# A change to a kernel

A Trainium2 kernel in raw Bass. Each change is traced through the code before it is run; then its result is given, and at the end why.

## The inputs

The reference program's inputs, by name, type and shape:

~~~text
x: float32 [6250, 96]
src: int32 [200000]
dst: int32 [200000]
edge_attr_96: float32 [200000, 96]
L0_gnn_W: float32 [96, 96]
L0_gnn_att_src: float32 [96]
L0_gnn_att_dst: float32 [96]
L0_gnn_bias: float32 [96]
L1_gnn_W_pre: float32 [96, 96]
L1_gnn_b_pre: float32 [96]
L1_gnn_W1: float32 [96, 96]
L1_gnn_b1: float32 [96]
L1_gnn_W2: float32 [96, 96]
L1_gnn_b2: float32 [96]
~~~

## The kernel

This version passes the check below. Parts that the changes do not touch are left out, as marked.

~~~python
from contextlib import ExitStack
import concourse.bass as bass
from concourse import mybir
FP32 = mybir.dt.float32
INT32 = mybir.dt.int32
INT16 = mybir.dt.int16
BF16 = mybir.dt.bfloat16
ALU = mybir.AluOpType
ACT = mybir.ActivationFunctionType
AX = mybir.AxisListType
P = 128
TILES = 8
SLOTS = 5
RING = 3
WIN = 72
SLIM = 40
# ... lines 17 to 19 left out
SLOPE = 0.2
EPS = 1e-5
CB = 4
BOOKED = 5
PART = 7
ROW3, ROW3_PITCH = 214, 216
HOTS = 2
def gnn(nc, x, src, dst, edge_attr, w0, att_src, att_dst, bias0, w_pre, b_pre, w1, b1, w2, b2, out):
    N, D = x.shape
    E = src.shape[0]
    GE = P * TILES
    GROUPS = -(-E // GE)
    ROUNDS = (GROUPS - 1) // SLOTS
# ... lines 33 to 39 stand in the diff
    CHUNKS = -(-N // CN)
    LAST_N = N - (CHUNKS - 1) * CN
    assert LAST_N <= P and CHUNKS % RING == 1
    FULL = N // P
    NP = CHUNKS * CN
    assert NP >= N + WIN
    SLIM_G = SLIM_ROUNDS * SLOTS
    TG = GROUPS - SLIM_G
    TAB_G = (SLIM_G, TG)
    EVEN = TG // 16 * 16
    assert SLIM_G <= TG <= P and 1 < SLIM_ROUNDS < ROUNDS and EVEN < TG - 1
    MB = 3
    MN = MB * P
    MCHUNKS = -(-(FULL + 1 - CB) // MB)
    REST_B = FULL + 1 - MCHUNKS * MB
    assert 1 <= REST_B <= CB
    LAST_P = (N - FULL * P) // 16 * 16
    assert 0 < LAST_P < N - FULL * P
    STORED = 16 * (MCHUNKS + 3 + (REST_B > 1))
    DUE = 16
    assert MCHUNKS < DUE
    MAXW = -(-(N - 1) // SLIM)
    BITS = N.bit_length()
    ctx = ExitStack()
    with ctx:
        def sb(name, shape, dt=FP32):
            return ctx.enter_context(nc.sbuf_tensor(name, shape, dt))
        def sem(name):
            return ctx.enter_context(nc.semaphore(name))
# ... lines 69 to 71 left out
        table1 = nc.dram_tensor("table1", (N, D), FP32, kind="Internal").ap()
        iota = sb("iota", [P, NP], mybir.dt.int16)
        node = sb("node", [P, 2 * NP])
        adst, peak = node[:, 0:NP], node[:, NP:2 * NP]
        acc = sb("acc", [D1, NP])
        x1 = sb("x1", [P, NP // P, D2])
# ... lines 78 to 83 left out
        onehot = sb("onehot", [P, SLOTS, TILES * WIN])
        other = sb("other", [P, TILES * WIN])
        score = sb("score", [P, TILES * WIN])
        top = sb("top", [P, WIN])
# ... lines 88 to 113 left out
        xs = sb("xs", [P, 1, CB * D])
        hot = sb("hot", [P, HOTS, PART, 3 * ROW3], BF16)
# ... lines 116 to 122 left out
        rowt = sb("rowt", [P, 1, CB * D])
# ... lines 124 to 150 left out
        due_tab = sb("due_tab", [1, ROUNDS + 1], INT32)
# ... lines 152 to 168 left out
        pair = ctx.enter_context(nc.psum_tensor("pair", [P, 2, 512], FP32))
        bank = [ctx.enter_context(nc.psum_tensor(f"bank{i}", [P, 512], FP32)) if i not in (3, 4) else pair[:, i - 3, :]
# ... lines 171 to 204 left out
        m_x1 = sem("m_x1")
# ... lines 206 to 209 left out
        m_g = sem("m_g")
        m_st = sem("m_st")
# ... lines 212 to 220 left out
        f_o = sem("f_o")
        f_st = sem("f_st")
        f_v = sem("f_v")
        class Edge:
            def __init__(self, n):
# ... lines 226 to 231 left out
                self.acc = sem(f"e{n}_acc")
                self.v = sem(f"e{n}_v")
        class Top:
            def __init__(self, n):
                self.top = sem(f"{n}_top")
# ... lines 237 to 240 left out
                self.score = sem(f"{n}_score")
                self.slope = sem(f"{n}_slope")
                self.given = sem(f"{n}_given")
                self.shift = sem(f"{n}_shift")
# ... lines 245 to 247 left out
        h_zero = sem("h_zero")
# ... lines 249 to 253 left out
        g_src = sem("g_src")
        g_go = sem("g_go")
        g_src16 = sem("g_src16")
# ... lines 257 to 259 left out
        e0, e1 = Edge(0), Edge(1)
        t0, tx = Top("t0"), Top("tx")
        x0_acc, x1_acc = sem("x0_acc"), sem("x1_acc")
        x0_v, x1_v = sem("x0_v"), sem("x1_v")
        e0_far = sem("e0_far")
        e0_part = sem("e0_part")
        e0_score = sem("e0_score")
        e1_hot, e1_msg, x1_hot = sem("e1_hot"), sem("e1_msg"), sem("x1_hot")
        e1_fed = sem("e1_fed")
# ... lines 269 to 276 stand in the diff
        p_since = bank[7][0:1, 0:2 * MCHUNKS]
        p_acc1, px_acc1 = bank[6][0:D, MN:MN + WIN], bank[6][0:D, 0:WIN]
        p_got = [bank[i][:, 0:3 * D] for i in (0, 1, 2, 5, 7)]
        p_attr = pair.rearrange("p h n -> p (h n)")[:, 0:TILES * D]
        p_dst1 = pair.rearrange("p h n -> p (h n)")[:, TILES * D:TILES * D + TILES]
        assert SLOTS <= 5 and MN + WIN <= 512
        def place0(u, it):
            return rows_next[:, u, :] if second(it) else rows[:, u, :]
        def rows0(u, it):
# ... lines 286 to 299 stand in the diff
            return bass.ds(c * CN, CN)
        def first(it):
            return isinstance(it, int) and it == 0
        def second(it):
            return isinstance(it, int) and it == 1
        def x_here(eng, c):
            for i, (a, b) in enumerate(parts):
                if a <= c < b:
                    eng.wait_ge(s_x[i], 16)
            if c == CHUNKS - 1:
                eng.wait_ge(s_x[-1], 16)
        def groups(eng, body, after_round=None, alone=0):
            def one(it, w, then):
                for u in range(SLOTS):
                    body(it * SLOTS + u, it, u, (w,) * (SLOTS - u) + (then,) * (u + 1))
# ... lines 315 to 318 left out
            with eng.Fori(alone, SLIM_ROUNDS - 1) as it:
                one(it, SLIM, SLIM)
            one(SLIM_ROUNDS - 1, SLIM, WIN)
            with eng.Fori(SLIM_ROUNDS, ROUNDS - 1) as it:
                one(it, WIN, WIN)
            one(ROUNDS - 1, WIN, WIN)
            return body(LAST, ROUNDS, 0, (WIN,))
# ... lines 326 to 333 stand in the diff
                n_reg, chunk_reg = due_regs[eng]
                eng.reg_alu(n_reg, packed, DUE - 1, ALU.bitwise_and)
                eng.reg_alu(chunk_reg, packed, DUE.bit_length() - 1, ALU.logical_shift_right)
# ... lines 337 to 344 stand in the diff
        def every_chunk(*stages):
            for t in range(-max(lead for lead, _ in stages), CHUNKS):
                for lead, body in stages:
                    c = t + lead
                    if 0 <= c < CHUNKS:
                        body(c, c % RING, c // RING)
        def gathered(g, it):
            return 16 * (TILES * it + (LAST_T if g is LAST else TILES))
        def booked(it, u):
            return u < BOOKED and it is not ROUNDS and not first(it)
# ... lines 355 to 370 left out
        class Steps:
            def __init__(self, eng, s, base, most):
                self.eng, self.s, self.base, self.n, self.most = eng, s, base, 0, most
            def step(self, ins):
                self.n += 1
                assert self.n <= self.most
                ins.then_inc(self.s, 1)
            def wait(self, n=None):
                self.eng.wait_ge(self.s, self.base + (n or self.n))
            def link(self, ins):
                self.step(ins)
                self.wait()
            def done(self):
                assert self.n == self.most
        block = ctx.enter_context(nc.Block())
        @block.sync
        def _(sp):
# ... lines 388 to 399 left out
            sp.dma_start(x1[0:LAST_N, (CHUNKS - 1) * CB, 0:D], x[(CHUNKS - 1) * CN:N, :]).then_inc(s_x[-1], 16)
            for u in range(SLOTS):
                indices(dst_i, dst, u, e0.dst[u])
            for u in range(SLOTS):
                sp.wait_ge(e0.src[u], 16)
                sp.dma_start(src_next[:, u, :],
                             src[(SLOTS + u) * GE:(SLOTS + u + 1) * GE].rearrange("(p j) -> p j", j=TILES))\
                    .then_inc(e0.src[u], 16)
# ... lines 408 to 417 left out
            def store_table():
                with sp.Fori(0, CHUNKS - 1) as c:
                    sp.wait_ge(a_row, c + 1)
                    sp.dma_start(table0[bass.ds(c * CN, CN), :].rearrange("(b p) d -> p b d", p=P),
                                 x1[:, bass.ds(c * CB, CB), :]).then_inc(a_st, 16)
                sp.wait_ge(a_row, CHUNKS)
                sp.dma_start(table0[(CHUNKS - 1) * CN:N, :], x1[0:LAST_N, (CHUNKS - 1) * CB, :]).then_inc(a_st, 16)
            def load_edges(e, attrs):
                def body(g, it, u, ws):
# ... lines 427 to 444 left out
            def load_booked(g, u):
                cut = P * (TILES - 1)
                sp.wait_ge(e1.free, g + 1)
                sp.dma_start(src_i[:, u, 0:TILES - 1], src[bass.ds(g * GE, cut)].rearrange("(p j) -> p j", j=TILES - 1))\
                    .then_inc(e1.src[u], 16)
                sp.dma_start(dst_i[:, u, 0:TILES - 1], dst[bass.ds(g * GE, cut)].rearrange("(p j) -> p j", j=TILES - 1))\
                    .then_inc(e1.dst[u], 16)
                sp.dma_start(dst_i[:, u, TILES - 1:TILES], dst[bass.ds(g * GE + cut, P)].rearrange("(p j) -> p j", j=1))\
                    .then_inc(e1.dst[u], 16)
                sp.dma_start(attr[:, u, 0:(TILES - 1) * D],
                             edge_attr[bass.ds(g * GE, cut), :].rearrange("(p j) d -> p (j d)", j=TILES - 1))\
                    .then_inc(e1.attr[u], 16)
                sp.dma_start(attr[:, u, (TILES - 1) * D:TILES * D], edge_attr[bass.ds(g * GE + cut, P), :])\
                    .then_inc(e1.attr[u], 16)
            def load_booked_src(it):
                sp.wait_ge(g_src16, it + 1)
                for k in range(BOOKED):
                    at = ((it + (it is not ROUNDS - 1)) * SLOTS + k) * GE + P * (TILES - 1)
# ... lines 463 to 468 stand in the diff
                landed = h_in[min(c, ERA - 2)]
                sp.dma_start(h32[:, a:full, :], table1[a * P:full * P, :].rearrange("(a p) d -> p a d", p=P))\
                    .then_inc(landed, 16)
                if full < b:
                    sp.dma_start(h32[0:N - FULL * P, FULL, :], table1[FULL * P:N, :]).then_inc(landed, 16)
            plain = load_edges(e1, True)
            def load1(g, it, u, ws):
                if booked(it, u):
                    load_booked(g, u)
                else:
# ... lines 479 to 493 stand in the diff
            pool.wait_ge(s_const, 1)
            pool.affine_select(out=ident[:, :], in_=ident[:, :], compare_op=ALU.not_equal, fill=1.0,
                               base=0, pattern=[[-1, P]], channel_multiplier=1).then_inc(s_const, 1)
            pool.iota(group_no[:, :], pattern=[[SLIM_G, 2]], base=1, channel_multiplier=1)
            pool.iota(chunk_end[:, :], pattern=[[MN, MCHUNKS]], base=MN, channel_multiplier=0)
            pool.iota(steps_i[:, 0, :], pattern=[[SLIM, MAXW]], base=SLIM, channel_multiplier=0)
            pool.iota(steps_i[:, 1, :], pattern=[[WIN, MAXW]], base=WIN, channel_multiplier=0).then_inc(s_const, 1)
# ... lines 501 to 503 left out
            def gather(e, table, width):
                def body(g, it, u, ws):
                    if g is LAST:
                        pool.wait_ge(s_last, 16)
                        pool.wait_ge(e.free, LAST + 1)
# ... lines 509 to 537 left out
            pool.wait_ge(m_st, STORED)
            groups(pool, gather(e1, table1, D), alone=1)
        @block.scalar
        def _(act):
# ... lines 542 to 551 left out
            act.dma_start(dsts[TG - 1:TG, 1, tail:GE].rearrange("p (a b) -> p a b", b=rep),
                          dst[E - rep:E].rearrange("(p a b) -> p a b", p=1, a=1)
                          .broadcast_to([1, (GE - tail) // rep, rep])).then_inc(s_dsts, 16)
# ... lines 555 to 557 left out
            def turned(c, u, r):
                act.wait_ge(a_t, c + 1)
                act.activation(acc[0:D, columns(c)], bank[6][0:D, :], ACT.Copy).then_inc(a_tc, 1)
            def columns0(c, u, r):
                act.wait_ge(a_col, c + 1)
                act.activation(adst[:, columns(c)], bank[u][:, :], ACT.Copy)
                act.activation(zcol[:, u, :], bank[3 + u][:, :], ACT.Copy, scale=SLOPE).then_inc(a_colc, 1)
# ... lines 565 to 567 left out
            def away(g, it, u, w):
                first = act.value_load(win_tab[0:1, 0, bass.ds(g, 1)], min_val=0, max_val=(MAXW + 1) << BITS)
                act.reg_alu(act_lo[u], first, (1 << BITS) - 1, ALU.bitwise_and)
                lo = act.snap(act_lo[u], min_val=0, max_val=N - 1)
# ... lines 572 to 578 stand in the diff
            def given(g, it, u, w):
                lo = act.snap(act_lo[u], min_val=0, max_val=N - 1)
                act.wait_ge(t0.shift, g + 1)
                act.activation(p_dst[:, 0:w], adst[:, bass.ds(lo, w)], ACT.Copy)
                if first(it):
                    act.wait_ge(e0_score, g + 1)
                else:
                    act.wait_ge(e0.rows[u], gathered(g, it))
                act.activation(p_src, rows0(u, it)[:, :, D1], ACT.Copy).then_inc(t0.given, 1)
            def weights(g, it, u, ws):
                w = ws[0]
# ... lines 590 to 596 stand in the diff
                    if u < SLOTS - 1:
                        given(g + 1, it, u + 1, ws[1])
                    else:
# ... lines 600 to 606 stand in the diff
                    with act.Fori(0, further) as k:
                        act.wait_ge(tx.score, before + k + 1)
                        act.activation(fade_x[:, 0:w], drop[:, 0:w], ACT.Exp)
                        act.activation(onehot_x[:, 0:TILES * w], score[:, 0:TILES * w], ACT.Exp).then_inc(tx.w, 1)
                if u == SLOTS - 1 and it is not ROUNDS - 1:
                    away(g + 2, it + 1, 1, ws[2])
# ... lines 613 to 615 left out
            def middle(c, blocks=MB):
                table_for(ACT.Tanh, 0)
                act.wait_ge(m_rden, c + 1)
                for b in range(blocks):
                    last = act.activation(rowu[:, 0, b * D:(b + 1) * D], p_node[:, b * D1:b * D1 + D], ACT.Tanh,
                                          scale=rden[:, 0, b:b + 1])
                last.then_inc(m_th, 1)
# ... lines 623 to 628 stand in the diff
                act.activation(acc[0:D, nodes(c, blocks)], colw[0:D, 0, 0:blocks * P], ACT.Copy).then_inc(m_acc, 1)
                table_for(ACT.Gelu, 2)
                act.wait_ge(m_h, c + 1)
                act.wait_ge(m_st, 16 * (c + 1))
# ... lines 633 to 639 stand in the diff
                                  by_block(rowt[:, 0, :])[:, 0:MB, :]).then_inc(stored, 16)
                    return
                full = blocks - 1
# ... lines 643 to 651 stand in the diff
            act.sem_inc(t0.shift, 1)
            away(0, 0, 0, SLIM)
            act.wait_ge(a_peak, CHUNKS + RING)
            given(0, 0, 0, SLIM)
            away(1, 0, 1, SLIM)
            def middle_due(it):
                due(act, it, middle)
                table_for(ACT.Exp, 3)
            groups(act, weights, middle_due, alone=2)
            rest(act, middle)
            def final(c, blocks=MB):
# ... lines 663 to 670 left out
                act.wait_ge(f_st, 16 * (c + 1))
                act.wait_ge(f_var, c + 2)
                act.activation(var[:, 1, 0:blocks], var[:, 0, 0:blocks], ACT.Sqrt).then_inc(f_dev, 1)
                act.wait_ge(f_o, c + 1)
                store(out, c, blocks, f_st)
            def feed(g, it, u):
                act.wait_ge(e1_msg, g + 1)
                act.wait_ge(e1.dst[u], loaded1(it, u))
                act.activation(p_dst1, dst_i[:, u, :], ACT.Copy)
                act.wait_ge(e1.attr[u], loaded1(it, u))
                act.activation(p_attr, attr[:, u, :], ACT.Copy).then_inc(e1_fed, 1)
# ... lines 682 to 687 left out
            def ahead(g, it, u, ws):
                if first(it):
                    if u == 0:
                        shorten_src(it)
                    for c in MARKED[u]:
                        act.wait_ge(h_in[min(c, ERA - 2)], 16 if c < ERA - 2 else 48)
                        act.activation(tab[:, piece(c), 0, :], h32[:, piece(c), :], ACT.Copy).then_inc(h_hi, 1)
                        act.wait_ge(h_rest, c + 1)
                        act.activation(tab[:, piece(c), 1, :], h32[:, piece(c), :], ACT.Copy).then_inc(h_mid, 1)
                if g is not LAST:
                    feed(g + 1, it + (u + 1) // SLOTS, (u + 1) % SLOTS)
            def final_due(it):
                due(act, it, final)
                if fetching(it):
# ... lines 702 to 707 stand in the diff
            act.wait_ge(f_st, STORED)
        @block.tensor
        def _(pe):
            pe.wait_ge(s_w0, 16 * 3)
# ... lines 712 to 731 left out
            def lines(c, u, r):
# ... lines 733 to 741 left out
                if c == AT_WINDOWS + 1:
                    pe.wait_ge(s_begun, 1)
                    pe.matmul(p_since, begun_col[:, :], ident[0:2 * MCHUNKS, 0:2 * MCHUNKS], start=True, stop=True)\
# ... lines 745 to 747 left out
            pe.matmul(p_acc0, zeros[:, 0:D1], zeros[:, 0:WIN], start=True, stop=True).then_inc(e0.acc, 1)
            pe.wait_ge(s_tab, 2)
            def spread_top(t, n, w):
                pe.wait_ge(t.top, n)
# ... lines 752 to 761 stand in the diff
                further = pe.value_load(win_tab[0:1, 1, bass.ds(g, 1)], min_val=0, max_val=MAXW)
                with pe.If(further > 0):
                    before = pe.value_load(win_tab[0:1, 2, bass.ds(g, 1)], min_val=0, max_val=GROUPS * MAXW)
                    with pe.Fori(0, further) as k:
                        spread_top(tx, before + k + 1, w)
                        pe.wait_ge(tx.w, before + k + 1)
                        window_sum(px_acc0, onehot_x[:, :], it, u, range(TILES), w).then_inc(x0_acc, 1)
# ... lines 769 to 779 stand in the diff
                for b in range(blocks):
                    last = pe.matmul(p_node[:, b * D1:(b + 1) * D1], colv[:, 0, b * P:(b + 1) * P], w0x[:, :],
                                     start=True, stop=True)
                last.then_inc(m_t, 1)
                pe.wait_ge(m_x1, c + 1)
                for b in range(blocks):
                    last = pe.transpose(p_node2[0:D, b * P:(b + 1) * P], xs[:, 0, b * D:(b + 1) * D], ident[:, :])
# ... lines 787 to 791 left out
                last.then_inc(m_h, 1)
            pe.wait_ge(s_w, 16 * 7)
            spread_top(t0, 1, SLIM)
            groups(pe, attend, alone=2)
# ... lines 796 to 805 stand in the diff
                if first(it):
                    pe.wait_ge(h_tab, c + 1)
                if c == 0:
                    pe.wait_ge(g_out, it * 2 + 1)
                for i, a in enumerate(range(PIECE[c], PIECE[c + 1])):
                    for t in range(BOOKED):
                        last = pe.matmul(p_got[t], hot[:, c % HOTS, i, t * P:(t + 1) * P],
                                         tab[:, a, :, :].rearrange("p k d -> p (k d)"), start=a == 0, stop=a == NB - 1)
                last.then_inc(g_done, 1)
            def final(c, blocks=MB):
                pe.wait_ge(f_var, c + 1)
                pe.matmul(p_node[0:D, 0:blocks * P], w1s[:, :], acc[0:D, nodes(c, blocks)], start=True, stop=True)\
# ... lines 818 to 824 left out
                                        ident[0:D, 0:D])
                last.then_inc(f_t, 1)
            def gather_sum(g, it, u, ws):
                w = ws[0]
# ... lines 829 to 835 stand in the diff
                    with pe.Fori(0, further) as k:
                        pe.wait_ge(x1_hot, before + k + 1)
                        window1(px_acc1, onehot_x[:, :], u, x1_acc, w)
                if u == SLOTS - 1:
                    due(pe, it, final)
                if fetching(it):
# ... lines 842 to 849 stand in the diff
            v.sem_inc(e1.free, SLOTS - 1)
            v.sem_inc(a_peak, RING)
            v.memset(x1[:, N // P:NP // P, 0:D], 0.0).then_inc(s_fill, 1)
            v.memset(x1[:, :, D:D1], 1.0)
# ... lines 854 to 859 left out
            v.memset(top[:, :], 0.0)
# ... lines 861 to 878 left out
            def rows_made(c, u, r):
                x_here(v, c)
                chunk = x1[:, bass.ds(c * CB, CB), :]
                v.tensor_tensor(by_block(rowu[:, u, :]), chunk[:, :, 0:D],
                                w0src[:, None, :].broadcast_to([P, CB, D]), ALU.mult).then_inc(a_v, 1)
                v.wait_ge(a_v, c + 1)
                v.tensor_reduce(chunk[:, :, D1], by_block(rowu[:, u, :]), AX.X, ALU.add).then_inc(a_row, 1)
            spare = attr[:, 3, :].rearrange("p (j d) -> p j d", j=TILES)
            def score_column(u):
                v.wait_ge(e0.rows[u], 16 * TILES)
# ... lines 889 to 891 left out
                v.tensor_reduce(rows0(u, 0)[:, :, D1], spare, AX.X, ALU.add).then_inc(e0_score, 1)
            def spans():
# ... lines 894 to 896 left out
                v.tensor_reduce(high[:, :], dsts[:, :, :], AX.X, ALU.max).then_inc(s_v, 1)
                v.wait_ge(s_v, 1)
                v.tensor_tensor(high[:, :], high[:, :], low[:, :], ALU.subtract).then_inc(s_v, 1)
# ... lines 900 to 902 left out
                v.tensor_tensor(begun[:, :, :], low[:, None, :].broadcast_to([TG, MCHUNKS, 2]),
                                chunk_end[:, :, None].broadcast_to([TG, MCHUNKS, 2]), ALU.is_lt).then_inc(s_v, 1)
# ... lines 905 to 907 left out
                v.tensor_reduce(extra[:, :], more[:, :, :], AX.X, ALU.add).then_inc(s_tab0, 1)
# ... lines 909 to 914 left out
            def windows_made():
# ... lines 916 to 921 left out
                v.tensor_tensor_scan(upto[:, :], run[:, :], line[:, 1, :], 0.0, ALU.mult, ALU.add).then_inc(s_v, 1)
                v.wait_ge(s_v, 5)
                v.tensor_tensor(win_tab[:, 2, 0:GROUPS], upto[:, :], line[:, 1, :], ALU.subtract).then_inc(s_tab, 1)
            def due_made():
                v.wait_ge(s_since, 1)
                v.wait_ge(s_const, 4)
                v.tensor_reduce(since[:, :], p_since.rearrange("p (c k) -> p c k", k=2), AX.X, ALU.max).then_inc(s_v, 1)
# ... lines 929 to 935 left out
                v.tensor_reduce(ready_n[:, 1:ROUNDS + 1], ready[:, :, :], AX.X, ALU.add).then_inc(s_v, 1)
                v.wait_ge(s_v, 8)
                v.scalar_tensor_tensor(due_tab[:, :], ready_n[:, 0:ROUNDS + 1], DUE - 1.0, ready_n[:, 1:ROUNDS + 2],
                                       ALU.mult, ALU.add).then_inc(s_tab, 1)
# ... lines 940 to 961 left out
            def window(u, name):
                if u == 0:
                    windows["before"] = v.snap(prev_reg, min_val=0, max_val=N - 1)
                    windows["now"] = v.snap(now_reg, min_val=0, max_val=(MAXW + 1) << BITS)
# ... lines 966 to 969 left out
                lo = v.snap(lo_reg, True, min_val=0, max_val=N - 1)
                further = v.snap(further_reg, True, min_val=0, max_val=MAXW)
                return lo, further, windows["before"]
            def scores(st, lo, it, u, w):
                st.link(v.tensor_tensor(wide(other, w), over_window(dst_i[:, u, :], w),
# ... lines 975 to 982 stand in the diff
            def top_node(st, t, n, w):
                v.wait_ge(t.topt, n)
                st.link(v.tensor_reduce(top_col[0:w, :], p_top[0:w, :], AX.X, ALU.max))
                v.tensor_scalar(top_diag[0:w, 0:w], ident[0:w, 0:w], top_col[0:w, 0:1], None, ALU.mult)\
                    .then_inc(t.diag, 1)
            def candidate(st, t, n, here, w):
                v.wait_ge(t.topb, n)
                st.link(v.tensor_tensor(cand[:, 0:w], p_topb[:, 0:w], adst[:, here], ALU.add))
                st.link(v.scalar_tensor_tensor(cand[:, 0:w], cand[:, 0:w], SLOPE, cand[:, 0:w], ALU.mult, ALU.max))
            STEPS0 = 8
            STEPSX = 11
            def attend(g, it, u, ws):
                w = ws[0]
                lo, further, prev = window(u, "0_" + named(it, u, ws))
                st = Steps(v, e0.v, g * STEPS0, STEPS0)
# ... lines 998 to 1014 stand in the diff
                st.step(v.tensor_tensor(drop[:, 0:w], peak[0:D1, here], newp[0:D1, 0:w], ALU.subtract))
                before_here = bass.ds(prev, w)
                st.link(v.tensor_tensor(acc[:, before_here], acc[:, before_here], fade[:, (u - 1) % SLOTS, 0:w], ALU.mult))
# ... lines 1018 to 1024 stand in the diff
                with v.If(further > 0):
                    before = v.value_load(win_tab[0:1, 2, bass.ds(g, 1)], min_val=0, max_val=GROUPS * MAXW)
                    v.reg_mov(at_reg, lo)
                    with v.Fori(0, further) as k:
                        v.wait_ge(t0.w, g + 2)
# ... lines 1030 to 1051 stand in the diff
                if g is not LAST:
                    set_window(lo, after, (u + 1) % SLOTS)
                return lo
            def normed(st, y, blocks, made, rooted, n, to, given):
                for b in range(blocks):
                    last = v.bn_stats(bst[:, b, :], y[:, b, :])
                st.link(last)
# ... lines 1059 to 1061 left out
                st.link(last)
                here = slice(0, blocks)
                v.tensor_scalar(var[:, 0, here], mv[:, 0, :].rearrange("p (b k) -> p b k", k=2)[:, here, 1], EPS, None,
                                ALU.add).then_inc(made, 1)
# ... lines 1066 to 1076 left out
            def middle(c, blocks=MB):
                st = Steps(v, m_v, c * 8, 8)
                v.tensor_copy(colv[:, 0, 0:blocks * P], acc[:, nodes(c, blocks)]).then_inc(m_col, 1)
                v.wait_ge(m_t, c + 1)
                st.link(v.tensor_scalar(den[:, 0, 0:blocks], by_block(p_node[:, :], D1)[:, 0:blocks, D], 1e-16, None,
                                        ALU.add))
                v.reciprocal(rden[:, 0, 0:blocks], den[:, 0, 0:blocks]).then_inc(m_rden, 1)
                v.wait_ge(m_th, c + 1)
                y = by_block(rowu[:, 0, :])[:, 0:blocks, :]
                st.link(v.tensor_tensor(y, y, x1[:, bass.ds(c * MB, blocks), 0:D], ALU.add))
                normed(st, y, blocks, m_var, m_dev, c + 1, by_block(xs[:, 0, :]), m_x1)
                st.done()
            def middle_due(it):
                v.wait_ge(e0.free, it * SLOTS + 2 * SLOTS - 1)
# ... lines 1091 to 1104 stand in the diff
            v.sem_inc(f_var, 1)
            v.tensor_copy(key[:, :], key_i[:, :])
            def marks(it, c):
                if c == 0:
                    v.wait_ge(g_src16, it + 2)
                if not first(it) or c >= HOTS:
                    v.wait_ge(g_done, it * ERA + c - HOTS + 2)
                for i, a in enumerate(range(PIECE[c], PIECE[c + 1])):
                    last = v.tensor_scalar(hot[:, c % HOTS, i, :].rearrange("p (r e) -> p r e", r=3),
                                           src16[:, :, 0:ROW3], key[:, a:a + 1], None, ALU.is_equal)
                last.then_inc(g_hot, 1)
            def split_and_mark(it, c):
                v.wait_ge(h_hi, c + 1)
                v.tensor_tensor(h32[:, piece(c), :], h32[:, piece(c), :], tab[:, piece(c), 0, :], ALU.subtract).then_inc(h_rest, 1)
                marks(it, c)
                v.wait_ge(h_mid, c + 1)
                v.tensor_tensor(tab[:, piece(c), 2, :], h32[:, piece(c), :], tab[:, piece(c), 1, :], ALU.subtract).then_inc(h_tab, 1)
# ... lines 1122 to 1126 left out
            def marked(g, it, u, lo, w):
                v.wait_ge(e1_fed, g + 1)
                v.tensor_tensor(wide(onehot[:, u, :], w), over_window(p_dst1, w),
                                over_tiles(iota[:, bass.ds(lo, w)], w), ALU.is_equal).then_inc(e1_hot, 1)
            def multiplied(it, u, tiles):
                v.wait_ge(e1.rows[u], gathered1(it, u))
                return v.tensor_tensor(rows[:, u, 0:tiles * D], rows[:, u, 0:tiles * D], p_attr[:, 0:tiles * D], ALU.mult)
# ... lines 1134 to 1137 left out
            def added(g, prev, w):
                v.wait_ge(e1.acc, g + 1)
                here = bass.ds(prev, w)
                v.tensor_tensor(acc[0:D, here], acc[0:D, here], p_acc1[:, 0:w], ALU.add).then_inc(e1.free, 1)
            def message(g, it, u, ws):
                w = ws[0]
                lo, further, prev = window(u, "1_" + named(it, u, ws))
                if booked(it, u) and u == 0:
# ... lines 1146 to 1148 left out
                    taken(it, range(1))
                    multiplied_fetched(it, u).then_inc(e1_msg, 1)
                    taken(it, range(1, BOOKED))
                else:
# ... lines 1153 to 1159 stand in the diff
                    before = v.value_load(win_tab[0:1, 2, bass.ds(g, 1)], min_val=0, max_val=GROUPS * MAXW)
                    v.reg_mov(at_reg, lo)
                    with v.Fori(0, further) as k:
                        v.reg_add(at_reg, at_reg, w)
                        at = v.snap(at_reg, min_val=0, max_val=N - 1)
                        v.tensor_tensor(wide(onehot_x, w), over_window(dst_i[:, u, :], w),
                                        over_tiles(iota[:, bass.ds(at, w)], w), ALU.is_equal).then_inc(x1_hot, 1)
                        v.wait_ge(x1_acc, before + k + 1)
                        v.wait_ge(e1.free, g + SLOTS)
                        v.tensor_tensor(acc[0:D, bass.ds(at, w)], acc[0:D, bass.ds(at, w)], px_acc1[:, 0:w], ALU.add)\
                            .then_inc(x1_v, 1)
                        v.wait_ge(x1_v, before + k + 1)
# ... lines 1172 to 1185 left out
            def final(c, blocks=MB):
                st = Steps(v, f_v, c * 7, 7)
                v.wait_ge(f_g2, c + 1)
                v.tensor_tensor(colv[0:D, 0, 0:blocks * P], colv[0:D, 0, 0:blocks * P], acc[0:D, nodes(c, blocks)],
                                ALU.add).then_inc(f_s, 1)
                v.wait_ge(f_t, c + 1)
                y = by_block(rowu[:, 0, :])[:, 0:blocks, :]
                st.link(v.tensor_tensor(y, by_block(p_node[:, :])[:, 0:blocks, :], x1[:, bass.ds(c * MB, blocks), 0:D],
                                        ALU.add))
                normed(st, y, blocks, f_var, f_dev, c + 1, by_block(rowt[:, 0, :]), f_o)
                v.wait_ge(f_o, c + 1)
                st.done()
            def final_due(it):
                v.wait_ge(e1.free, it * SLOTS + 2 * SLOTS - 1)
# ... lines 1200 to 1211 stand in the diff
    import numpy as _np
    import concourse.bacc as _bacc
    from concourse import mybir as _mybir
    from concourse.bass_utils import run_bass_kernel_spmd as _run
# ... lines 1216 to 1226 left out
~~~

## The check

Each version is built for the chip and then run in the instruction-level simulator with its race detector on. The run must end, and the outputs must be finite and agree with the reference within bounds. A version can fail by a data race, a semaphore race, a deadlock, NaN or inf, wrong values, a read of memory that it has not written, or a refusal by the build. The simulator fills memory that was never written with NaN and refuses most reads of bytes that still belong to an earlier tile.

## Change 1, to the kernel above

~~~diff
--- before.py
+++ after.py
@@ -33,7 +33,7 @@
     LAST = GROUPS - 1
     LAST_E = E - LAST * GE
     LAST_T = next(t for t in range(1, TILES + 1) if LAST_E % t == 0 and LAST_E // t <= P)
-    assert LAST == ROUNDS * SLOTS
+    assert LAST == ROUNDS * SLOTS and LAST_T == TILES // 2
     D1 = D + 1
     D2 = D + 2
     CN = CB * P
@@ -269,8 +269,8 @@
         p_top, p_topb, p_newp = bank[0][0:WIN, 0:P], bank[1][:, 0:WIN], bank[1][:, P:P + WIN]
         p_acc0, px_acc0 = bank[2][0:D1, 0:WIN], bank[2][0:D1, P:P + WIN]
         p_src, p_dst = bank[5][:, 0:TILES], bank[5][:, P:P + WIN]
-        def p_slope(w):
-            return pair[:, :, 0:TILES // 2 * w].rearrange("p h (j n) -> p h j n", n=w)
+        def p_slope(w, n=TILES):
+            return pair[:, 0:n // (TILES // 2), 0:TILES // 2 * w].rearrange("p h (j n) -> p h j n", n=w)
         p_node, p_node2 = bank[6], bank[7]
         p_line = bank[7][0:1, 0:2 * GROUPS]
         p_begun = bank[7][0:2 * MCHUNKS, 2 * GROUPS:2 * GROUPS + TG]
@@ -286,14 +286,16 @@
             return place0(u, it).rearrange("p (j d) -> p j d", j=TILES)
         def rows1(u):
             return rows[:, u, 0:TILES * D].rearrange("p (j d) -> p j d", j=TILES)
-        def wide(t, w):
-            return t[:, 0:TILES * w].rearrange("p (j n) -> p j n", j=TILES)
-        def over_tiles(t, w):
-            return t[:, None, :].broadcast_to([P, TILES, w])
-        def over_window(t, w):
-            return t[:, :, None].broadcast_to([P, TILES, w])
-        def by_half(t, w):
-            return t[:, 0:TILES * w].rearrange("p (h j n) -> p h j n", h=2, n=w)
+        def tiles_of(g):
+            return LAST_T if g is LAST else TILES
+        def wide(t, w, n=TILES):
+            return t[:, 0:n * w].rearrange("p (j n) -> p j n", j=n)
+        def over_tiles(t, w, n=TILES):
+            return t[:, None, :].broadcast_to([P, n, w])
+        def over_window(t, w, n=TILES):
+            return t[:, 0:n, None].broadcast_to([P, n, w])
+        def by_half(t, w, n=TILES):
+            return t[:, 0:n * w].rearrange("p (h j n) -> p h j n", j=TILES // 2, n=w)
         def by_block(t, w=D):
             return t[:, 0:CB * w].rearrange("p (b d) -> p b d", d=w)
         def columns(c):
@@ -326,8 +328,11 @@
         def named(it, u, ws):
             return f"{u}_{ws[0]}_{isinstance(it, int)}_{it is ROUNDS}_{first(it)}_{second(it)}"
         due_regs = {}
-        def due(eng, k, body):
-            packed = eng.value_load(due_tab[0:1, bass.ds(k, 1)], min_val=0, max_val=(MCHUNKS + 1) * DUE)
+        def due_chunks(eng, k):
+            return eng.value_load(due_tab[0:1, bass.ds(k, 1)], min_val=0, max_val=(MCHUNKS + 1) * DUE)
+        def due(eng, k, body, packed=None):
+            if packed is None:
+                packed = due_chunks(eng, k)
             with eng.If((packed & (DUE - 1)) > 0):
                 if eng not in due_regs:
                     due_regs[eng] = eng.alloc_register("due"), eng.alloc_register("chunk")
@@ -337,8 +342,8 @@
                 with eng.Fori(0, eng.snap(n_reg, min_val=0, max_val=MCHUNKS)):
                     body(eng.snap(chunk_reg, min_val=0, max_val=MCHUNKS - 1))
                     eng.reg_add(chunk_reg, chunk_reg, 1)
-        def rest(eng, body):
-            due(eng, ROUNDS, body)
+        def rest(eng, body, packed=None):
+            due(eng, ROUNDS, body, packed)
             body(MCHUNKS, REST_B)
         def nodes(c, blocks):
             return bass.ds(c * MN, blocks * P)
@@ -463,6 +468,10 @@
                     sp.dma_start(src_all[:, k * P:(k + 1) * P],
                                  src[bass.ds(at, P)].rearrange("(p e) -> p e", p=1).broadcast_to([P, P]))\
                         .then_inc(g_src, 16)
+            def store_end(dram, stored):
+                for a, b in ((0, LAST_P), (LAST_P, N - FULL * P)):
+                    sp.dma_start(dram[FULL * P + a:FULL * P + b, :], by_block(rowt[:, 0, :])[a:b, REST_B - 1, :])\
+                        .then_inc(stored, 16)
             def load_table(c):
                 a, b = PIECE[c], PIECE[c + 1]
                 full = min(b, FULL)
@@ -479,15 +488,20 @@
                     plain(g, it, u, ws)
                 if u == 0 and it is not ROUNDS:
                     load_booked_src(it)
+                if first(it) and u == SLOTS - 2:
+                    sp.wait_ge(m_g, MCHUNKS + 1)
+                    store_end(table1, m_st)
                 if first(it) and u == SLOTS - 1:
+                    sp.wait_ge(h_zero, 1)
                     sp.wait_ge(m_st, STORED)
                     for c in range(ERA):
                         load_table(c)
             store_table()
             groups(sp, load_edges(e0, False), alone=2)
             sp.wait_ge(e0.free, GROUPS + SLOTS)
-            sp.wait_ge(h_zero, 1)
             groups(sp, load1, alone=1)
+            sp.wait_ge(f_o, MCHUNKS + 1)
+            store_end(out, f_st)
         @block.gpsimd
         def _(pool):
             pool.memset(ident[:, :], 0.0).then_inc(s_const, 1)
@@ -572,7 +586,7 @@
                 act.wait_ge(e0.dst[u], 16 * (it + 1))
                 act.activation(far_dst[:, u, :], dst_i[:, u, :], ACT.Copy, scale=-FAR).then_inc(e0_far, 1)
                 act.wait_ge(e0_far, g + 1)
-                for j in range(TILES):
+                for j in range(tiles_of(g)):
                     last = act.activation(wide(onehot[:, u, :], w)[:, j, :], iota[:, bass.ds(lo, w)], ACT.Square,
                                           scale=FAR, bias=far_dst[:, u, j:j + 1])
                 last.then_inc(t0.away, 1)
@@ -590,7 +604,7 @@
                 if g is not LAST and u > 0:
                     away(g + 1, it + (u + 1) // SLOTS, (u + 1) % SLOTS, ws[1])
                 act.wait_ge(t0.shift, g + 2)
-                act.activation(p_slope(w), by_half(score[:, :], w), ACT.Copy, scale=SLOPE).then_inc(t0.slope, 1)
+                act.activation(p_slope(w, tiles_of(g)), by_half(score[:, :], w, tiles_of(g)), ACT.Copy, scale=SLOPE).then_inc(t0.slope, 1)
                 act.wait_ge(t0.newp, g + 1)
                 act.activation(p_newp[:, 0:w], newp[:, 0:w], ACT.Copy).then_inc(t0.newpb, 1)
                 if g is not LAST:
@@ -600,7 +614,7 @@
                         given(g + 1, it + 1, 0, ws[1])
                 act.wait_ge(t0.score, g + 1)
                 act.activation(fade[:, u, 0:w], drop[:, 0:w], ACT.Exp)
-                act.activation(onehot[:, u, 0:TILES * w], score[:, 0:TILES * w], ACT.Exp).then_inc(t0.w, 1)
+                act.activation(onehot[:, u, 0:tiles_of(g) * w], score[:, 0:tiles_of(g) * w], ACT.Exp).then_inc(t0.w, 1)
                 further = act.value_load(win_tab[0:1, 1, bass.ds(g, 1)], min_val=0, max_val=MAXW)
                 with act.If(further > 0):
                     before = act.value_load(win_tab[0:1, 2, bass.ds(g, 1)], min_val=0, max_val=GROUPS * MAXW)
@@ -623,6 +637,8 @@
                 table_for(ACT.Sqrt, 1)
                 act.wait_ge(m_var, c + 1)
                 act.activation(var[:, 1, 0:blocks], var[:, 0, 0:blocks], ACT.Sqrt).then_inc(m_dev, 1)
+                act.wait_ge(m_x1, c + 1)
+                act.activation(x1[:, bass.ds(c * MB, blocks), 0:D], by_block(xs[:, 0, :])[:, 0:blocks, :], ACT.Copy)
                 act.wait_ge(m_x1t, c + 1)
                 act.activation(colw[0:D, 0, 0:blocks * P], p_node2[0:D, 0:blocks * P], ACT.Copy).then_inc(m_colw, 1)
                 act.wait_ge(m_colw, c + 1)
@@ -633,7 +649,6 @@
                 act.activation(rowt[:, 0, 0:blocks * D], p_node2[:, 0:blocks * D], ACT.Gelu).then_inc(m_g, 1)
                 act.wait_ge(m_g, c + 1)
                 store(table1, c, blocks, m_st)
-                act.activation(x1[:, bass.ds(c * MB, blocks), 0:D], by_block(xs[:, 0, :])[:, 0:blocks, :], ACT.Copy)
             def store(dram, c, blocks, stored):
                 if c is not MCHUNKS:
                     act.dma_start(dram[bass.ds(c * MN, MN), :].rearrange("(b p) d -> p b d", p=P),
@@ -643,9 +658,6 @@
                 if full:
                     act.dma_start(dram[c * MN:FULL * P, :].rearrange("(b p) d -> p b d", p=P),
                                   by_block(rowt[:, 0, :])[:, 0:full, :]).then_inc(stored, 16)
-                for a, b in ((0, LAST_P), (LAST_P, N - FULL * P)):
-                    act.dma_start(dram[FULL * P + a:FULL * P + b, :], by_block(rowt[:, 0, :])[a:b, full, :])\
-                        .then_inc(stored, 16)
             act.sem_inc(t0.w, 1)
             act.sem_inc(m_st, 16)
             act.sem_inc(f_st, 16)
@@ -702,6 +714,7 @@
                     shorten_src(it + 1)
             act.sem_inc(e1_msg, 1)
             act.sem_inc(g_src16, 1)
+            act.wait_ge(h_zero, 1)
             feed(0, 0, 0)
             groups(act, ahead, final_due, alone=1)
             rest(act, final)
@@ -752,10 +765,10 @@
                 pe.transpose(p_top, top[:, :], ident[:, :]).then_inc(t.topt, 1)
                 pe.wait_ge(t.diag, n)
                 pe.matmul(p_topb[:, 0:w], ones[0:w, :], top_diag[0:w, 0:w], start=True, stop=True).then_inc(t.topb, 1)
-            def window_sum(total, weights, it, u, tiles, w):
+            def window_sum(total, weights, it, u, tiles, w, most=TILES):
                 for j in tiles:
                     last = pe.matmul(total[:, 0:w], rows0(u, it)[:, j, 0:D1], wide(weights, w)[:, j, :],
-                                     start=j == 0, stop=j == TILES - 1)
+                                     start=j == 0, stop=j == most - 1)
                 return last
             def attend(g, it, u, ws):
                 w = ws[0]
@@ -769,11 +782,13 @@
                         pe.wait_ge(x0_v, (before + k + 1) * 11)
                 pe.wait_ge(t0.w, g + 2)
                 pe.wait_ge(e0.free, g + SLOTS)
+                if g is LAST:
+                    window_sum(p_acc0, onehot[:, u, :], it, u, range(LAST_T), w, LAST_T).then_inc(e0.acc, 1)
+                    return
                 window_sum(p_acc0, onehot[:, u, :], it, u, range(TILES // 2), w)
-                if g is not LAST and u == SLOTS - 1:
+                if u == SLOTS - 1:
                     due(pe, it, middle)
-                if g is not LAST:
-                    spread_top(t0, g + 2, ws[1])
+                spread_top(t0, g + 2, ws[1])
                 window_sum(p_acc0, onehot[:, u, :], it, u, range(TILES // 2, TILES), w).then_inc(e0.acc, 1)
             def middle(c, blocks=MB):
                 pe.wait_ge(m_col, c + 1)
@@ -796,10 +811,10 @@
             rest(pe, middle)
             pe.wait_ge(m_g, MCHUNKS + 1)
             pe.matmul(p_acc1, zeros[:, 0:D], zeros[:, 0:WIN], start=True, stop=True).then_inc(e1.acc, 1)
-            def window1(total, hot, u, counted, w):
-                for j in range(TILES):
+            def window1(total, hot, u, counted, w, most=TILES):
+                for j in range(most):
                     last = pe.matmul(total[:, 0:w], rows1(u)[:, j, :], wide(hot, w)[:, j, :],
-                                     start=j == 0, stop=j == TILES - 1)
+                                     start=j == 0, stop=j == most - 1)
                 last.then_inc(counted, 1)
             def fetch(it, c):
                 pe.wait_ge(g_hot, it * ERA + c + 1)
@@ -829,7 +844,7 @@
                 pe.wait_ge(e1_hot, g + 1)
                 pe.wait_ge(e1_msg, g + 2)
                 pe.wait_ge(e1.free, g + SLOTS)
-                window1(p_acc1, onehot[:, u, :], u, e1.acc, w)
+                window1(p_acc1, onehot[:, u, :], u, e1.acc, w, tiles_of(g))
                 further = pe.value_load(win_tab[0:1, 1, bass.ds(g, 1)], min_val=0, max_val=MAXW)
                 with pe.If(further > 0):
                     before = pe.value_load(win_tab[0:1, 2, bass.ds(g, 1)], min_val=0, max_val=GROUPS * MAXW)
@@ -842,8 +857,9 @@
                     for c in FETCHED[u]:
                         fetch(it, c)
             groups(pe, gather_sum, alone=1)
+            left = due_chunks(pe, ROUNDS)
             pe.wait_ge(e1.free, GROUPS + SLOTS)
-            rest(pe, final)
+            rest(pe, final, left)
         @block.vector
         def _(v):
             v.sem_inc(e0.free, SLOTS - 1)
@@ -975,8 +991,8 @@
                                         over_tiles(iota[:, bass.ds(lo, w)], w), ALU.not_equal))
                 st.link(v.scalar_tensor_tensor(wide(other, w), wide(other, w), NEG,
                                                over_window(rows0(u, it)[:, :, D1], w), ALU.mult, ALU.add))
-            def largest(t, w):
-                v.tensor_reduce(top[:, 0:w], other[:, 0:TILES * w].rearrange("p (j n) -> p n j", j=TILES), AX.X, ALU.max)\
+            def largest(t, w, n=TILES):
+                v.tensor_reduce(top[:, 0:w], other[:, 0:n * w].rearrange("p (j n) -> p n j", j=n), AX.X, ALU.max)\
                     .then_inc(t.top, 1)
             def shift(st, lo, w):
                 st.step(v.tensor_tensor(wide(score, w), wide(other, w), over_tiles(adst[:, bass.ds(lo, w)], w), ALU.add))
@@ -998,17 +1014,19 @@
                 v.wait_ge(t0.away, g + 1)
                 v.wait_ge(t0.given, g + 1)
                 here = bass.ds(lo, w)
-                st.link(v.scalar_tensor_tensor(wide(other, w), wide(onehot[:, u, :], w), -1.0,
-                                               over_window(p_src, w), ALU.mult, ALU.add))
-                largest(t0, w)
+                n = tiles_of(g)
+                st.link(v.scalar_tensor_tensor(wide(other, w, n), wide(onehot[:, u, :], w, n), -1.0,
+                                               over_window(p_src, w, n), ALU.mult, ALU.add))
+                largest(t0, w, n)
                 after = None if g is LAST else load_window(g + 1)
                 v.wait_ge(t0.w, g + 1)
-                v.tensor_tensor(wide(score, w), wide(other, w), over_tiles(p_dst[:, 0:w], w), ALU.add).then_inc(t0.shift, 1)
+                v.tensor_tensor(wide(score, w, n), wide(other, w, n), over_tiles(p_dst[:, 0:w], w, n), ALU.add)\
+                    .then_inc(t0.shift, 1)
                 if first(it) and u < SLOTS - 1:
                     score_column(u + 1)
                 top_node(st, t0, g + 1, w)
                 v.wait_ge(t0.slope, g + 1)
-                st.step(v.tensor_tensor(by_half(score, w), by_half(score, w), p_slope(w), ALU.max))
+                st.step(v.tensor_tensor(by_half(score, w, n), by_half(score, w, n), p_slope(w, n), ALU.max))
                 candidate(st, t0, g + 1, here, w)
                 v.tensor_tensor(newp[:, 0:w], cand[:, 0:w], peak[:, here], ALU.max).then_inc(t0.newp, 1)
                 v.wait_ge(t0.newp, g + 1)
@@ -1018,7 +1036,7 @@
                 v.wait_ge(e0.acc, g + 1)
                 v.tensor_tensor(acc[:, before_here], acc[:, before_here], p_acc0[:, 0:w], ALU.add).then_inc(e0.free, 1)
                 v.wait_ge(t0.newpb, g + 1)
-                v.tensor_tensor(wide(score, w), wide(score, w), over_tiles(p_newp[:, 0:w], w), ALU.subtract)\
+                v.tensor_tensor(wide(score, w, n), wide(score, w, n), over_tiles(p_newp[:, 0:w], w, n), ALU.subtract)\
                     .then_inc(t0.score, 1)
                 st.step(v.tensor_tensor(peak[:, here], cand[:, 0:w], peak[:, here], ALU.max))
                 st.done()
@@ -1030,22 +1048,22 @@
                         v.wait_ge(e0.free, g + SLOTS)
                         v.reg_add(at_reg, at_reg, w)
                         at = v.snap(at_reg, min_val=0, max_val=N - 1)
-                        n = v.snap(before + k, min_val=0, max_val=GROUPS * MAXW)
+                        nx = v.snap(before + k, min_val=0, max_val=GROUPS * MAXW)
                         there = bass.ds(at, w)
-                        sx = Steps(v, x0_v, n * STEPSX, STEPSX)
+                        sx = Steps(v, x0_v, nx * STEPSX, STEPSX)
                         scores(sx, at, it, u, w)
                         largest(tx, w)
                         shift(sx, at, w)
-                        top_node(sx, tx, n + 1, w)
+                        top_node(sx, tx, nx + 1, w)
                         v.scalar_tensor_tensor(wide(score, w), wide(score, w), SLOPE, wide(score, w), ALU.mult, ALU.max)
-                        candidate(sx, tx, n + 1, there, w)
+                        candidate(sx, tx, nx + 1, there, w)
                         sx.link(v.tensor_tensor(newp[:, 0:w], cand[:, 0:w], peak[:, there], ALU.max))
                         sx.step(v.tensor_tensor(drop[:, 0:w], peak[0:D1, there], newp[0:D1, 0:w], ALU.subtract))
                         v.tensor_tensor(wide(score, w), wide(score, w), over_tiles(newp[:, 0:w], w),
                                         ALU.subtract).then_inc(tx.score, 1)
                         sx.wait()
                         sx.step(v.tensor_tensor(peak[:, there], cand[:, 0:w], peak[:, there], ALU.max))
-                        v.wait_ge(x0_acc, n + 1)
+                        v.wait_ge(x0_acc, nx + 1)
                         sx.link(v.tensor_tensor(acc[:, there], acc[:, there], fade_x[:, 0:w], ALU.mult))
                         sx.link(v.tensor_tensor(acc[:, there], acc[:, there], px_acc0[:, 0:w], ALU.add))
                         sx.done()
@@ -1091,14 +1109,15 @@
                 due(v, it, middle)
             set_window(0, load_window(0), 0)
             prev = groups(v, attend, middle_due, alone=2)
+            left = due_chunks(v, ROUNDS)
             v.wait_ge(e0.acc, GROUPS + 1)
             v.tensor_tensor(acc[:, bass.ds(prev, WIN)], acc[:, bass.ds(prev, WIN)], fade[:, 0, :], ALU.mult).then_inc(s_v, 1)
             v.wait_ge(s_v, 9)
             v.tensor_tensor(acc[:, bass.ds(prev, WIN)], acc[:, bass.ds(prev, WIN)], p_acc0, ALU.add).then_inc(e0.free, 1)
             v.wait_ge(e0.free, GROUPS + SLOTS)
+            rest(v, middle, left)
             v.memset(h32[:, FULL, :], 0.0)
             v.memset(src_all[:, BOOKED * P:HC], 0).then_inc(h_zero, 1)
-            rest(v, middle)
             v.wait_ge(m_acc, MCHUNKS + 1)
             v.sem_inc(g_done, 1)
             v.sem_inc(g_out, 1)
@@ -1153,7 +1172,7 @@
                     marked(g, it, u, lo, w)
                     if booked(it, u):
                         multiplied_fetched(it, u)
-                    multiplied(it, u, TILES - booked(it, u)).then_inc(e1_msg, 1)
+                    multiplied(it, u, tiles_of(g) - booked(it, u)).then_inc(e1_msg, 1)
                     added(g, prev, w)
                 after = None if g is LAST else load_window(g + 1)
                 with v.If(further > 0):
@@ -1200,12 +1219,13 @@
                 due(v, it, final)
             set_window(0, load_window(0), 0)
             prev = groups(v, message, final_due, alone=1)
+            left = due_chunks(v, ROUNDS)
             v.wait_ge(e1.acc, GROUPS + 1)
             v.wait_ge(e1.free, GROUPS + SLOTS - 1)
             v.tensor_tensor(acc[0:D, bass.ds(prev, WIN)], acc[0:D, bass.ds(prev, WIN)], p_acc1, ALU.add)\
                 .then_inc(e1.free, 1)
             v.wait_ge(e1.free, GROUPS + SLOTS)
-            rest(v, final)
+            rest(v, final, left)
 _INS = ['x', 'src', 'dst', 'edge_attr_96', 'L0_gnn_W', 'L0_gnn_att_src', 'L0_gnn_att_dst', 'L0_gnn_bias',
         'L1_gnn_W_pre', 'L1_gnn_b_pre', 'L1_gnn_W1', 'L1_gnn_b1', 'L1_gnn_W2', 'L1_gnn_b2']
 def kernel(**inputs):
~~~

### Trace

1. Hunks in order.
 - Assert `LAST_T == TILES // 2`.
 - `p_slope`, `wide`, `over_tiles`, `over_window` and `by_half` take a tile count; `tiles_of(g)` is new.
 - `due` is split so that `due_chunks` can load the packed word earlier; `rest` takes it.
 - SP: `store_end` issues the two ragged-end stores (`rowt`, `m_st`/`f_st`); the `h_zero` wait moves into `load1` at u=4; a wait on `m_g` and a store are added at u=3; a tail store follows `f_o`.
 - ACT: `away`, the slope copy and the weights' Exp are trimmed; the x1 copy moves up behind `m_x1`; `store` loses the ragged end; `h_zero` is waited on before `feed(0, 0, 0)`.
 - PE: `window_sum` and `window1` take `most`; the last group returns early; `left` is hoisted.
 - DVE: trimmed operands in `attend`; `n` becomes `nx` in the further loop; `left` is hoisted; the `h32`/`src_all` memsets move behind `rest(v, middle, left)`; `multiplied` is trimmed.

2. Shapes with n=4, w=72. `wide(score, 72, 4)` is columns 0:288 viewed [P,4,72]. `by_half` with j=4 gives h=1: [P,1,4,72]. `p_slope(72, 4)` is `pair[:, 0:1, 0:288]` viewed [P,1,4,72], which agrees. With n=8, h=2 and `pair[:, 0:2, 0:288]`, the same views as before. 288 fp32 fit in the 512 of one bank. `t[:, 0:n, None]` over an eight-wide `t` is [P,4,1], broadcast to [P,4,72]. Every operand stays in the memory it had before, and each DVE op here has at most one PSUM tensor: `p_src`, `p_dst`, `p_slope` or `p_newp`.

3. Does `g is LAST` choose the same count on every engine? `groups` passes the object `LAST` in its final call. ACT's `away` instead gets `g + 1` from group LAST-1, a computed integer. `SLIM_G <= TG <= P` bounds GROUPS at 256, so LAST is at most 255 and Python shares that integer. Were it another object, `away` would only write eight tiles instead of four, and readers use the first four. `one` passes register values or integers below LAST, so no other group is trimmed.

4. Last group of layer 0, data. `away` writes tiles 0..3 of `onehot`; DVE reads four to make `other`; `largest` reduces four; `score` is written, sloped, maximised and shifted over four; the Exp writes `onehot[:, u, 0:288]`; PE reads `range(LAST_T)` with stop at j=3. Start is at j=0, so the accumulation group opens and closes on one set of matmuls. Each count is the same, so no reader meets tile 4. Each semaphore keeps one increment: `t0.away`, `t0.shift`, `t0.slope`, `t0.score`, `t0.w`, `e0.acc`. The early return drops only `due` and `spread_top`, both of which the old code already skipped for LAST.

5. Does the further loop of the last group still see eight tiles? `scores` rewrites `other` over eight from `dst_i` and `rows0`, `shift` rewrites `score` over eight, and the ACT loop writes `onehot_x` over `TILES * w`. Nothing there reads a trimmed result: `here`-side `peak` and `acc` come from complete windows. In layer 1 `onehot_x` is also made over eight; `rows1` tiles 4..7 are unmultiplied now, but they count only where `dst_i` matches. How `dst_i` is padded there is in lines left out, and the diff changes no such line. The rename to `nx` matters: `n` stays the tile count, and `nx * STEPSX`, `nx + 1` are used consistently.

6. Layer 1 last group: `booked(ROUNDS, 0)` is False, so `multiplied(it, u, 4)` covers `rows[:, 0, 0:4*D]` and `p_attr[:, 0:4*D]`, and `window1` takes four. `marked` still makes eight, a superset.

7. x1 copy moved up. It writes x1 block columns that DVE reads in `y + x1`. That read is a `st.link`, hence complete before `normed`, whose last act is the `m_x1` increment; ACT waits `m_x1 >= c+1`. It reads `xs`, made at that same increment. The overwrite of `xs` by chunk c+1 needs `m_dev` c+2, which ACT increments after the copy on its FIFO queue. No cycle: `m_x1` needs only `m_dev`, incremented one line earlier. Layer 1's reading of x1 is many ACT increments later.

8. Ragged-end store. The old code sliced block `full = blocks - 1`; the new takes `REST_B - 1`, the same block, and the same rows from `FULL * P`. SP waits `m_g >= MCHUNKS + 1`, reached by the Gelu of the rest chunk that filled `rowt`. Count: 16 initial, MCHUNKS times 16, 16 if REST_B > 1, 32 from SP: equal to STORED. Could SP's increments satisfy an ACT wait early? The last such wait, `16 * (MCHUNKS + 1)`, precedes that Gelu on ACT, so SP's increments all come later; every remaining wait asks for the full total. The Trainium skill's DMA page warns that two transfers in flight sharing a semaphore can fill each other's count; a wait for the whole sum is immune.

9. Could the new position deadlock? At it=0 SP runs u=0..3. The printed `load_booked` needs `e1.free >= g+1`; if `plain` (left out) needs the same, g=3 needs 4, which `v.sem_inc(e1.free, SLOTS - 1)` already gives. u=0 also needs `g_src16 >= 1`, which ACT gives after `rest(act, middle)`. At u=3 SP waits `m_g`, which the rest of the middle supplies without SP. g=4 would need 5, meaning DVE past group 0's `multiplied`, which needs gathers, which need `m_st` STORED. The end store is issued at u=3, ahead of g=4, so the chain is open. At u=4 `h_zero` needs only DVE past its rest.

10. `h_zero` moved. Formerly it came before `rest(v, middle)`, so layer 1 loads already overlapped the rest; that overlap is not new. New is that SP's `src_all[:, 0:BOOKED*P]` loads can run beside the memset of `src_all[:, BOOKED*P:HC]`: disjoint columns. The reader `shorten_src` runs on ACT inside `ahead`, after `act.wait_ge(h_zero, 1)`. `load_table` writes `h32[..., FULL, :]` after SP's own `h_zero` wait at u=4. ACT's wait stands after its own rest and after its two `sem_inc`s, so DVE's rest, which needs ACT, can finish.

11. Final tail: SP waits `f_o >= MCHUNKS + 1`, set by `normed` into `rowt`; ACT's last `f_st` wait in `final` precedes `f_dev`, which precedes that `f_o`. ACT ends on `f_st` STORED, counting SP's 32. Is `rowt` overwritten by `final(0)` while the table1 end is still read? `final_due` waits for layer 1 groups, whose gathers follow `pool.wait_ge(m_st, STORED)`, hence completed stores.

12. `left`: `due_tab` was complete before the first `due`, and `due_chunks` is the same load placed before a semaphore wait. `prev` and `left` are separate values; nothing printed rewrites either.

13. Weighing. No fault follows from the printed lines. The residual risks are the assert on `LAST_T`, which rests on E, and unseen aliases. The riskiest new access is SP's read of `rowt` for the table1 end, closed by `sp.wait_ge(m_g, MCHUNKS + 1)` before it and the STORED waits after it. The forecast is a pass.

Verdict before the run: it passes the check (chance of passing: 83 in 100).

### Result

The version passed the check. It also gave the right result on a Trainium2 chip.

## Why change 1 passed

A near version failed with a data race:

~~~text
RaceCondition: Single-core race (core 0)
READ(node) without proper synchronization with prior op WRITE(node) which is DVE instruction #3127, but this READ is only synchronized with DVE instructions through #3125.
Prior Instruction I-17323 : DVE Memset out=[dt.int32@node_set+12400:[[13312, 128], [1, 2]]] mode=Const constant=0  update:S[h_zero]++1
Current Instruction I-5557 : ACT Activation wait:S[g_src]>=80 out=[dt.int16@node_set+24804:[[26624, 128], [216, 3], [1, 214]]] in=[dt.int32@node_set+11760:[[13312, 128], [1, 642]], 0, 1, 0] func=ActivationFunctionType.Copy  update:S[g_src16]++1
~~~

From that version to this one:

~~~diff
--- before.py
+++ after.py
@@ -489,7 +489,8 @@
                 if u == 0 and it is not ROUNDS:
                     load_booked_src(it)
-                if first(it) and u == SLOTS - 1:
+                if first(it) and u == SLOTS - 2:
                     sp.wait_ge(m_g, MCHUNKS + 1)
                     store_end(table1, m_st)
+                if first(it) and u == SLOTS - 1:
                     sp.wait_ge(h_zero, 1)
                     sp.wait_ge(m_st, STORED)
@@ -714,4 +715,5 @@
             act.sem_inc(e1_msg, 1)
             act.sem_inc(g_src16, 1)
+            act.wait_ge(h_zero, 1)
             feed(0, 0, 0)
             groups(act, ahead, final_due, alone=1)
~~~

The easiest place to break was the order between DVE's `v.memset(src_all[:, BOOKED * P:HC], 0)` and ACT's copy in `shorten_src`. The change moves that memset behind `rest(v, middle, left)` and removes SP's `h_zero` wait from before the layer 1 loads. SP now issues the first `src_all` loads at u=0 but waits on `h_zero` only at u=4, so a full `g_src` no longer shows that the memset has run.

The near version's message is this case. The memset writes two int32 columns at `node_set+12400`. ACT's copy waits `S[g_src]>=80`, the count of five loads of 16, and reads 642 columns from `node_set+11760`. The offset between them is 640, which is `BOOKED * P`, so the last two columns read are the zeroed ones.

The second hunk adds `act.wait_ge(h_zero, 1)` before `feed(0, 0, 0)`, and ACT comes to `shorten_src` only after it. It stands after ACT's `rest(act, middle)`, so DVE's rest can still finish. Before the change, SP's `sp.wait_ge(h_zero, 1)` ahead of `groups(sp, load1, alone=1)` made `g_src` carry that order.

The rule, from the message and the code: a wait on the loads' semaphore orders the loads and what their issuer had waited for before it issued them, and not another engine's work that the issuer had not waited for.

The trace in hindsight. The forecast was right. Step 10 decided it: it names the moved memset, its reader `shorten_src` and the ACT wait, though step 13 ranks the `rowt` store as riskier. Two steps have false words. Step 4: "The early return drops only `due` and `spread_top`"; it also skips the second `window_sum` of tiles 4 to 7 and its `e0.acc` increment, which the new branch replaces by one over `LAST_T` tiles. Step 5: "The rename to `nx` matters"; no line of `attend` reads the tile count `n` inside or after the further loop, so the old name would have done no harm.

Step 9 rests on `plain`, which is left out, and step 5 on the left-out padding of `dst_i`. The pass settles both doubts for this version only on the paths that the run took, and the build settles step 13's doubt over the `LAST_T` assert.

To carry over. When a wait is moved or taken from the engine that issues loads, check each reader that waited only on those loads' semaphore for other bytes in its operand, such as a memset tail, and find the wait that now orders them.
